# A change to a kernel

A Trainium2 kernel in Tile. Each change is traced through the code before it is run; then its result is given, and at the end why.

## The reference

~~~python
import numpy as np
import jax
import jax.numpy as jnp
def _softmax(x, axis=-1):
    return jax.nn.softmax(x, axis=axis)
def _gelu(x):
    return jax.nn.gelu(x, approximate=True)
def _silu(x):
    return jax.nn.silu(x)
def _sigmoid(x):
    return jax.nn.sigmoid(x)
def _layernorm(x, axis=-1, eps=1e-05):
    m = jnp.mean(x, axis=axis, keepdims=True)
    v = jnp.var(x, axis=axis, keepdims=True)
    return (x - m) / jnp.sqrt(v + eps)
def _scatter_add(tgt, idx, src, axis=0):
    return tgt.at[idx].add(src)
def _segment_sum(src, seg, n):
    return jax.ops.segment_sum(src, seg, n)
kernel_name = 'mk_xattn_seq_d1_seqx_r4_64a91f'
def setup_inputs(seed: int=0):
    np.random.seed(seed)
    _w = jnp.asarray
    def _rec_inputs():
        import jax
        import jax.numpy as jnp
        _rk = jax.random.key(seed)
        x = -0.000719 + 1.001 * jax.random.normal(jax.random.fold_in(_rk, 1), (16, 112, 320), jnp.float32)
        _lenS = 112 - jax.random.randint(jax.random.fold_in(_rk, 7), (16,), 0, max(1, 112 // 4) + 1, jnp.int32)
        _lenS2 = 375 - jax.random.randint(jax.random.fold_in(_rk, 8), (16,), 0, max(1, 375 // 4) + 1, jnp.int32)
        _ctx_2048P = jax.random.normal(jax.random.fold_in(_rk, 11), (16, 16, 512), jnp.float32)
        _ctx_2048c = jax.random.dirichlet(jax.random.fold_in(_rk, 511), 0.3 * jnp.ones((16,), jnp.float32), (16, 375))
        _ctx_2048t = jnp.einsum('bsk,bkd->bsd', _ctx_2048c, _ctx_2048P)
        _ctx_2048t = _ctx_2048t * jax.lax.rsqrt(jnp.mean(jnp.square(_ctx_2048t)) + 1e-12) * 0.953939
        ctx_2048 = 0.00257118 + 0.99863 * (_ctx_2048t + 0.3 * jax.random.normal(jax.random.fold_in(_rk, 611), (16, 375, 512), jnp.float32))
        fside_S_0 = jax.random.uniform(jax.random.fold_in(_rk, 12), (112,), jnp.float32, 0.0, 0.999706)
        return (x, ctx_2048, fside_S_0)
    x, ctx_2048, fside_S_0 = _rec_inputs()
    def _L0_xattn_setup():
        import jax, jax.numpy as jnp
        import numpy as np
        HEADS = 20
        NUM_TOKENS = 4
        IP_SCALE = 1.0
        SEM_SCALE = 0.5
        RESCALE = 1.0
        EPS = 1e-12
        def _l2norm(x, axis=-1):
            n = jnp.sqrt(jnp.sum(x * x, axis=axis, keepdims=True))
            return x / jnp.maximum(n, EPS)
        key = jax.random.key(seed)
        ks = jax.random.split(key, 10)
        B, S, C = (2, 256, 320)
        T, E = (81, 512)
        inp = {'hidden_states': jax.random.normal(ks[0], (B, S, C), jnp.float32), 'encoder_hidden_states': jax.random.normal(ks[1], (B, T, E), jnp.float32), 'spatial_mask': jax.random.uniform(ks[2], (S,), jnp.float32), 'W_q': jax.random.normal(ks[3], (C, C), jnp.float32) * C ** (-0.5), 'W_k': jax.random.normal(ks[4], (E, C), jnp.float32) * E ** (-0.5), 'W_v': jax.random.normal(ks[5], (E, C), jnp.float32) * E ** (-0.5), 'W_k_ip': jax.random.normal(ks[6], (E, C), jnp.float32) * E ** (-0.5), 'W_v_ip': jax.random.normal(ks[7], (E, C), jnp.float32) * E ** (-0.5), 'W_out': jax.random.normal(ks[8], (C, C), jnp.float32) * C ** (-0.5), 'b_out': jnp.zeros((C,), jnp.float32)}
        return inp
    _L0_xattn_all = _L0_xattn_setup()
    _L0_xattn_in = {k: v for k, v in _L0_xattn_all.items() if k in ('W_q', 'W_k', 'W_v', 'W_k_ip', 'W_v_ip', 'W_out', 'b_out')}
    del _L0_xattn_all
    return {'x': x, 'ctx_2048': ctx_2048, 'fside_S_0': fside_S_0, 'L0_xattn_W_q': _L0_xattn_in['W_q'], 'L0_xattn_W_k': _L0_xattn_in['W_k'], 'L0_xattn_W_v': _L0_xattn_in['W_v'], 'L0_xattn_W_k_ip': _L0_xattn_in['W_k_ip'], 'L0_xattn_W_v_ip': _L0_xattn_in['W_v_ip'], 'L0_xattn_W_out': _L0_xattn_in['W_out'], 'L0_xattn_b_out': _L0_xattn_in['b_out']}
def reference(x, ctx_2048, fside_S_0, L0_xattn_W_q, L0_xattn_W_k, L0_xattn_W_v, L0_xattn_W_k_ip, L0_xattn_W_v_ip, L0_xattn_W_out, L0_xattn_b_out):
    import jax
    import jax.numpy as jnp
    def _L0_xattn_ref(hidden_states, encoder_hidden_states, spatial_mask, W_q, W_k, W_v, W_k_ip, W_v_ip, W_out, b_out):
        import jax, jax.numpy as jnp
        import numpy as np
        HEADS = 20
        NUM_TOKENS = 4
        IP_SCALE = 1.0
        SEM_SCALE = 0.5
        RESCALE = 1.0
        EPS = 1e-12
        def _l2norm(x, axis=-1):
            n = jnp.sqrt(jnp.sum(x * x, axis=axis, keepdims=True))
            return x / jnp.maximum(n, EPS)
        B, S, C = hidden_states.shape
        H = HEADS
        Dh = C // H
        attn_scale = Dh ** (-0.5)
        residual = hidden_states
        text_ehs = encoder_hidden_states[:, :-NUM_TOKENS]
        ip_ehs = encoder_hidden_states[:, -NUM_TOKENS:]
        def heads(x):
            return x.reshape(B, -1, H, Dh).transpose(0, 2, 1, 3)
        q = heads(hidden_states @ W_q)
        k_t = heads(text_ehs @ W_k)
        v_t = heads(text_ehs @ W_v)
        scores_t = jnp.einsum('bhsd,bhtd->bhst', q, k_t) * attn_scale
        probs_t = jax.nn.softmax(scores_t, axis=-1)
        text_out = jnp.einsum('bhst,bhtd->bhsd', probs_t, v_t)
        text_out = text_out.transpose(0, 2, 1, 3).reshape(B, S, C)
        k_ip = heads(ip_ehs @ W_k_ip)
        v_ip = heads(ip_ehs @ W_v_ip)
        attn_scores = jnp.einsum('bhsd,bhnd->bhsn', q, k_ip) * attn_scale
        qsem = jnp.einsum('bhst,bte->bhse', probs_t, text_ehs)
        qsem = _l2norm(qsem)
        ip_n = _l2norm(ip_ehs)
        sem = jnp.einsum('bhse,bne->bhsn', qsem, ip_n)
        sem = jax.lax.stop_gradient(sem)
        fused = attn_scores + SEM_SCALE * sem
        probs_ip = jax.nn.softmax(fused, axis=-1)
        probs_ip = probs_ip * spatial_mask[None, None, :, None]
        ip_out = jnp.einsum('bhsn,bhnd->bhsd', probs_ip, v_ip)
        ip_out = ip_out.transpose(0, 2, 1, 3).reshape(B, S, C)
        out = text_out + IP_SCALE * ip_out
        out = out @ W_out + b_out
        out = out + residual
        return out / RESCALE
    x = _L0_xattn_ref(x, ctx_2048, fside_S_0, L0_xattn_W_q, L0_xattn_W_k, L0_xattn_W_v, L0_xattn_W_k_ip, L0_xattn_W_v_ip, L0_xattn_W_out, L0_xattn_b_out)
    return x
_drawn_inputs = setup_inputs
def setup_inputs(seed=0):
    import zlib
    import numpy as np
    out = dict(_drawn_inputs(seed))
    spreads = {'L0_xattn_b_out': (0.0, 0.1)}
    factors = {}
    for name, (base, spread) in spreads.items():
        noise = np.random.default_rng([zlib.crc32(name.encode()), seed]).standard_normal(out[name].shape)
        drawn = base * np.exp(spread * noise) if base else spread * noise
        out[name] = jnp.asarray(drawn.astype(out[name].dtype))
    for name, factor in factors.items():
        out[name] = (out[name] * factor).astype(out[name].dtype)
    return out
~~~

## The kernel

This version passes the check below.

~~~python
from contextlib import ExitStack
import concourse.bass as bass
import concourse.tile as tile
from concourse import mybir
from concourse.masks import make_identity
from concourse._compat import with_exitstack
F32 = mybir.dt.float32
F32R = mybir.dt.float32r
BF16 = mybir.dt.bfloat16
F16 = mybir.dt.float16
AF = mybir.ActivationFunctionType
ALU = mybir.AluOpType
AX = mybir.AxisListType
PSUM = bass.MemoryType.PSUM
S, C, E, H, DH = 112, 320, 512, 20, 16
TT, NI = 371, 4
TP = TT + 1
XW = NI + TP
EK = E // 128
HT = ((0, 0, 128, 0, 0, 8), (1, 0, 128, 64, 0, 8), (2, 0, 32, 0, 8, 2), (2, 32, 32, 64, 8, 2))
CK = ((0, 128), (1, 128), (2, 64))
T0 = (0, 116, 244)
TN = (116, 128, 127)
TE = (116, 244, 372)
US = 264
UO = DH + NI
UW = 2 * US + UO + TE[2]
MC = 4
NK = 2
MW = 72
LEAD = 11
STEP = 860.0
KR = 64
XO = C + KR
PW = TT
EPS = 1e-12
@with_exitstack
def xattn_kernel(ctx: ExitStack, tc: tile.TileContext, x, xT, cT, ipT, ipN, fs,
                 wq, wk, wvk, wki, wvi, wo, msk, one, out):
    nc = tc.nc
    NB = x.shape[0]
    NH = NB * H
    NTOK = ipN.shape[0]
    pe, act, dve, pool, sp = nc.tensor, nc.scalar, nc.vector, nc.gpsimd, nc.sync
    cp = ctx.enter_context(tc.tile_pool(name="cp", bufs=1))
    p1 = ctx.enter_context(tc.tile_pool(name="p1", bufs=1))
    p2 = ctx.enter_context(tc.tile_pool(name="p2", bufs=2))
    p3 = ctx.enter_context(tc.tile_pool(name="p3", bufs=3))
    dram = ctx.enter_context(tc.tile_pool(name="dram", bufs=1, space=bass.MemoryType.DRAM))
    psS = ctx.enter_context(tc.tile_pool(name="psS", bufs=2, space=PSUM))
    psT = ctx.enter_context(tc.tile_pool(name="psT", bufs=2, space=PSUM))
    psZ = ctx.enter_context(tc.tile_pool(name="psZ", bufs=2, space=PSUM))
    psM = psT
    psA = ctx.enter_context(tc.tile_pool(name="psA", bufs=2, space=PSUM))
    todo = {}
    now = [0]
    def at(delay, eng, fn):
        todo.setdefault((now[0] + delay, eng), []).append(fn)
    def run(eng):
        for fn in todo.pop((now[0], eng), []):
            fn()
    moves = []
    def restack(n=3):
        for _ in range(min(n, len(moves))):
            moves.pop(0)()
    def run_all():
        while todo:
            for eng in "avp":
                run(eng)
            restack(99)
            now[0] += 1
    class Chain:
        LAG = {"vv": 0, "va": 1, "vm": 2, "vp": 2, "av": 1, "am": 2, "aa": 0, "ma": 0, "mv": 0, "mm": 0,
               "pv": 2, "pp": 1, "pm": 1, "ap": 1, "mp": 1, "pa": 1, "vt": 1, "ta": 0}
        def __init__(self):
            self.ops, self.ready, self.last = [], 0, None
        def add(self, *ops):
            if not self.ops:
                self.last = None
            self.ops.extend(ops)
        def take(self, eng):
            if not self.ops or self.ops[0][0] != eng:
                return None
            if self.last and now[0] < self.last[1] + self.LAG[self.last[0] + eng]:
                return None
            op = self.ops.pop(0)
            op[1]()
            self.last = (eng, now[0])
            return op[2] if len(op) > 2 else 0
        def drain(self):
            while self.ops:
                self.ops.pop(0)[1]()
    mq, gq, dq = Chain(), Chain(), Chain()
    def trickle(n=1):
        for _ in range(n):
            for q in (mq, gq, dq):
                if q.take("v") is not None:
                    break
    banks = [(psA, "A"), (psZ, "Z"), (psS, "S"), (psT, "T")]
    def pA():
        banks.append(banks.pop(0))
        p, t = banks[-1]
        return p.tile([128, 512], F32, tag=t, name="pa")
    def pM():
        return psA.tile([128, 512], F32, tag="A", name="pm")
    pin = [False]
    def dma(q, dst, src):
        ins = q.dma_start(out=dst, in_=src)
        if pin[0]:
            tc.keep_in_program_order(ins)
    def pcopy(dst, src):
        pool.tensor_scalar(dst, src, 1.0, 1.0, ALU.mult, ALU.mult)
    def slot(u):
        return u[:, 0:3 * US].rearrange("p (k w) -> p k w", w=US)[:, :, 0:DH]
    ident = cp.tile([128, 128], F32, name="ident")
    make_identity(nc, ident)
    identh = cp.tile([128, 128], F16, name="identh")
    dve.tensor_copy(identh, ident)
    half = cp.tile([128, 5], F32, name="half")
    dve.memset(half, 0.5)
    KS = [cp.tile([128, H // 2, XW], F16, name=f"KS{i}") for i in range(NK)]
    QS = [cp.tile([128, H * S + 16], F16, name=f"QS{i}") for i in range(2)]
    QV = [t[:, 0:H * S].rearrange("p (h b s) -> p h b s", b=2, s=S) for t in QS]
    PL = [cp.tile([128, 3, 128], BF16, name=f"PL{i}") for i in range(4)]
    U = [[cp.tile([128, 2, UW], F32R, name=f"U{i}{j}") for j in range(2)] for i in range(2)]
    XX = [[cp.tile([128, EK, XO + XW], F32R, name=f"XX{i}{j}") for j in range(2)] for i in range(2)]
    PN = cp.tile([128, (LEAD + 2) * PW], F32, name="PN")
    Ub = [[cp.tile([128, UW], BF16, name=f"Ub{i}{j}") for j in range(2)] for i in range(2)]
    def ones(j):
        for p in (48, 112):
            dma(sp, KS[j][p:p + 3], one.rearrange("p (h t) -> p h t", t=XW))
    def fill_constants():
        for t in QS:
            dve.memset(t[:, H * S:], 0.0)
        for t in PL:
            dve.memset(t[:, :, S:128], 0.0)
        for i in range(2):
            dve.memset(U[i][0][:, :, UO + TE[0]:US].bitcast(F32), 0.0)
            dve.memset(Ub[i][0][:, UO + TE[0]:US], 0.0)
    def load(w, o, q=sp, k0=0, k1=9, buf=PN):
        rows, n = w.shape
        parts = []
        for k in range(k0, min(k1, -(-rows // 128)), 2):
            m = min(2, k1 - k, rows // 128 - k)
            raw = buf[:, o:o + max(m, 1) * n].rearrange("p (k c) -> p k c", c=n)
            o += 2 * n
            if m > 0:
                dma(q, raw[:, 0:m], w[128 * k:128 * (k + m)].rearrange("(k p) c -> p k c", p=128))
                parts.append((raw[:, 0:m], k, k + m, 128))
            else:
                r = rows - 128 * k
                dma(q, raw[0:r, 0], w[128 * k:rows])
                parts.append((raw[0:r, 0:1], k, k + 1, r))
        return parts
    def parts_of(parts, hi, lo, engs):
        for j, (raw, k0, k1, p) in enumerate(parts):
            e = engs[j]
            act.copy(hi[0:p, k0:k1], raw)
            e.tensor_tensor(lo[0:p, k0:k1], raw, hi[0:p, k0:k1].bitcast(F32), ALU.subtract)
    WQh, WQl = (cp.tile([128, 3, C], F32R, name=f"wq{j}") for j in range(2))
    WKh, WKl = (cp.tile([128, EK, 256], F32R, name=f"wk{j}") for j in range(2))
    WOh, WOl = (cp.tile([128, 3, C], F32R, name=f"wo{j}") for j in range(2))
    fst = cp.tile([S, 1], F32, name="fst")
    mskt = cp.tile([80, C], F16, name="mskt")
    iph = cp.tile([128, EK, NTOK], F32R, name="iph")
    ipl = cp.tile([128, EK, NTOK], F32R, name="ipl")
    kip = cp.tile([128, 2, 2, NTOK], F16, name="kip")
    kipr = cp.tile([128, NTOK], F16, name="kipr")
    vipd = dram.tile([NTOK, C], F32, name="vipd")
    def image_keys(ipTt, parts):
        for mt in range(3):
            ps = pA()
            n = 0
            for raw, k0, k1, _ in parts:
                for k in range(k0, k1):
                    pe.matmul(ps[:, 0:NTOK], raw[:, k - k0, 128 * mt:128 * mt + 128], ipTt[:, k], start=n == 0, stop=n == EK - 1)
                    n += 1
            if mt < 2:
                act.copy(kip[:, mt, 0], ps[:, 0:NTOK])
                dve.tensor_tensor(kip[:, mt, 1], ps[:, 0:NTOK], kip[:, mt, 0], ALU.subtract)
            else:
                act.copy(kipr, ps[:, 0:NTOK])
                dve.tensor_tensor(kipr[KR:128], ps[KR:128, 0:NTOK], kipr[KR:128], ALU.subtract)
    def image_norm(ipNt):
        ss = cp.tile([NTOK, 1], F32, name="ss")
        ipj = p2.tile([NTOK, E], F32, tag="V", name="ipj")
        dve.scalar_tensor_tensor(out=ipj, in0=ipNt, scalar=1.0, in1=ipNt, op0=ALU.mult, op1=ALU.mult, accum_out=ss)
        pool.tensor_tensor(ss, ss, half[0:NTOK, 0:1], ALU.pow)
        dve.tensor_scalar(ss, ss, EPS, None, ALU.max)
        dve.reciprocal(ss, ss)
        dve.tensor_scalar(ipj, ipNt, ss, None, ALU.mult)
        pt = pA()
        for k in range(EK):
            pe.transpose(pt[:, k * NTOK:(k + 1) * NTOK], ipj[:, k * 128:(k + 1) * 128], ident[0:NTOK, 0:NTOK])
        ptv = pt[:, 0:EK * NTOK].rearrange("p (k t) -> p k t", k=EK)
        act.copy(iph, ptv)
        dve.tensor_tensor(ipl, ptv, iph.bitcast(F32), ALU.subtract)
    def image_values(ipTt, parts):
        ps = pA()
        n = 0
        for raw, k0, k1, _ in parts:
            for k in range(k0, k1):
                ins = pe.matmul(ps[0:NTOK, 0:C], ipTt[:, k], raw[:, k - k0], start=n == 0, stop=n == EK - 1)
                if n == 0:
                    tc.keep_in_program_order(ins)
                n += 1
        vip = p1.tile([NTOK, C], F32, tag="xt", name="vip")
        act.copy(vip, ps[0:NTOK, 0:C])
        sp.dma_start(out=vipd, in_=vip)
    V, QP, RAW, XR, XS = {}, {}, {}, {}, {}
    NM, LS, IPS, ZT, QQ, RL, N2 = {}, {}, {}, {}, {}, {}, {}
    PF, PH, SP_, ZP, TPs = {}, {}, {}, {}, {}
    ready = set()
    seen = {"T": -1, "Z": -1, "K": -1, "R": -1, "U": -1, "M": -1}
    def fetch_ctx(b):
        for k in range(0, EK, 2):
            raw = p1.tile([128, 2, TP], F32, tag="craw", name="craw", bufs=2)
            dma(pool if b == 1 else sp, raw, cT[b, 128 * k:128 * k + 256].rearrange("(k p) t -> p k t", p=128))
            RAW[b, k], RAW[b, k + 1] = raw[:, 0], raw[:, 1]
    def fetch_x(g):
        w = min(2, NB - 2 * g) * S
        raw = p1.tile([128, 3, 2 * S], F32, tag="xr", name="xr")
        dma(sp, raw[:, :, 0:w], xT[:, 2 * g * S:2 * g * S + w].rearrange("(k p) t -> p k t", p=128))
        XR[g] = raw
    def qsplit(g):
        w = min(2, NB - 2 * g) * S
        raw = XR.pop(g)
        xh = p1.tile([128, 3, 2 * S], F32R, tag="xh", name="xh")
        xl = p1.tile([128, 3, 2 * S], F32R, tag="xl", name="xl")
        XS[g] = xh, xl
        for k0, k1, p in ((0, 2, 128), (2, 3, 64)):
            at(0, "a", lambda k0=k0, k1=k1, p=p: act.copy(xh[0:p, k0:k1, 0:w], raw[0:p, k0:k1, 0:w]))
            at(0, "v", lambda k0=k0, k1=k1, p=p: dve.tensor_tensor(
                xl[0:p, k0:k1, 0:w], raw[0:p, k0:k1, 0:w], xh[0:p, k0:k1, 0:w].bitcast(F32), ALU.subtract))
        at(0, "p", lambda: ready.add(("x", g)))
    open_ = [0]
    def close():
        open_[0] -= 1
    def qproj(g):
        w = min(2, NB - 2 * g) * S
        while ("x", g) not in ready:
            yield -1
        xh, xl = XS.pop(g)
        QP[g] = qp = p1.tile([128, 3, 2, 2 * S], F16, tag="qp", name="qp")
        for mt, m in CK:
            while open_[0] > 1:
                yield -1
            open_[0] += 1
            ps = pA()
            n = 0
            for k, p in CK:
                for a, b in ((WQh, xh), (WQl, xh), (WQh, xl)):
                    pe.matmul(ps[0:m, 0:w], a[0:p, k, 128 * mt:128 * mt + m], b[0:p, k, 0:w], start=n == 0, stop=n == 8)
                    n += 1
                    yield 105
            def evac(mt=mt, m=m, ps=ps):
                q1, q2 = (qp[0:m, mt, j, 0:w] for j in range(2))
                at(0, "a", lambda: act.activation(q1, ps[0:m, 0:w], AF.Copy, scale=0.25))
                at(0, "v", lambda: dve.scalar_tensor_tensor(out=q2, in0=ps[0:m, 0:w], scalar=0.25, in1=q1,
                                                            op0=ALU.mult, op1=ALU.subtract))
                at(0, "v", close)
            evac()
    def qstack(g):
        qp, w = QP[g], min(2, NB - 2 * g) * S
        assert seen["T"] >= H * (2 * g - 2) - 1
        for mt, p0, n, r0, h0, nh in HT:
            for r, c in enumerate((0, 0, 1)):
                moves.append(lambda mt=mt, p0=p0, n=n, r=r0 + 16 * r, c=c, h0=h0, nh=nh: sp.dma_start(
                    out=QS[g % 2][r:r + 16, 2 * S * h0:2 * S * (h0 + nh)].rearrange("p (h s) -> p h s", h=nh)[:, :, 0:w],
                    in_=qp[p0:p0 + n, mt, c, 0:w]))
    def split(b, k):
        Xh, Xl = (t[:, :, XO:XO + XW] for t in XX[b % 2])
        raw = RAW.pop((b, k))
        e, n = ((pool, "p") if k % 2 else (dve, "v"))
        at(0, "a", lambda: act.copy(Xh[:, k, NI:XW], raw))
        at(0, n, lambda: e.tensor_tensor(Xl[:, k, NI:XW], raw, Xh[:, k, NI:XW].bitcast(F32), ALU.subtract))
        if k == 0 and b > 0:
            image_columns(b)
        at(0, "p", lambda: ready.add((b, k)))
        if k == EK - 1 and b + 1 < NB:
            at(2, "p", lambda: fetch_ctx(b + 1))
    def image_columns(b):
        Xh, Xl = (t[:, :, XO:XO + XW] for t in XX[b % 2])
        at(0, "a", lambda: act.copy(Xh[:, :, 0:NI], iph[:, :, NI * b:NI * b + NI]))
        at(0, "v", lambda: dve.tensor_copy(Xl[:, :, 0:NI], ipl[:, :, NI * b:NI * b + NI].bitcast(F32)))
    def kvg(b):
        while seen["T"] < H * (b - NK + 1) - 1:
            yield -1
        XXh, XXl = XX[b % 2]
        Xh, Xl = (t[:, :, XO:XO + XW] for t in XX[b % 2])
        def stack(kps, mt, done):
            assert seen["T"] >= H * (b - NK + 1) - 1
            for mt_, p0, n, r0, h0, nh in HT:
                if mt_ != mt:
                    continue
                for r, c in ((0, 0), (2, 0), (1, 1)):
                    moves.append(lambda p0=p0, n=n, r=r0 + 16 * r, c=c, h0=h0, nh=nh: sp.dma_start(
                        out=KS[b % NK][r:r + 16, h0:h0 + nh, :], in_=kps[c][p0:p0 + n]))
            if done:
                moves.append(lambda: seen.update({done: b}))
        for mt in range(2):
            while open_[0] > 1:
                yield -1
            open_[0] += 1
            ps = pA()
            n = 0
            for k in range(EK):
                while (b, k) not in ready:
                    yield -1
                for a, x_ in ((WKh, Xh), (WKl, Xh), (WKh, Xl)):
                    pe.matmul(ps[:, 0:TP], a[:, k, 128 * mt:128 * mt + 128], x_[:, k, NI:XW], start=n == 0, stop=n == 11)
                    n += 1
                    yield 158
            def evac(mt=mt, ps=ps):
                kp = p2.tile([128, 2, XW], F16, tag="kp", name="kp")
                k1, k2 = (kp[:, j, NI:XW] for j in range(2))
                at(0, "a", lambda: act.copy(k1, ps[:, 0:TP]))
                at(0, "v", lambda: dve.tensor_tensor(k2, ps[:, 0:TP], k1, ALU.subtract))
                at(0, "v", close)
                at(0, "v", lambda: dve.tensor_copy(kp[:, :, 0:NI], kip[:, mt, :, NI * b:NI * b + NI]))
                at(0, "p", lambda: stack([kp[:, j] for j in range(2)], mt, "K" if mt else None))
            evac()
        yield 0
        while seen["Z"] < H * (b - 1) - 1:
            yield -1
        V[b] = Vt = p2.tile([128, 3, C], F32, tag="V", name="V")
        krt = p1.tile([128, 3, 2 * KR], F16, tag="krt", name="krt")
        u, ub = U[b % 2][0], Ub[b % 2][0]
        if b + 1 < NB:
            split(b + 1, 0)
        for t in range(3):
            if t == 1 and b % 2 and b + 1 < NB:
                qsplit((b + 1) // 2)
            if t == 2 and b % 2 and b + 1 < NB:
                yield from qproj((b + 1) // 2)
                at(1, "p", lambda: qstack((b + 1) // 2))
                if b + 3 < NB:
                    at(2, "p", lambda: fetch_x((b + 3) // 2))
            c0, w = NI + T0[t], NI + TE[t]
            for o, e in ((0, XO + w),) if t == 0 else ((XO, XO + w), (0, XO)):
                while open_[0] > 1:
                    yield -1
                open_[0] += 1
                ps = pA()
                n = 0
                for k in range(EK):
                    for a, x_ in ((Xh, XXh), (Xh, XXl), (Xl, XXh)):
                        pe.matmul(ps[:, 0:e - o], a[:, k, c0:c0 + 128], x_[:, k, o:e], start=n == 0, stop=n == 11)
                        n += 1
                        yield max((e - o) / 2.4, 107)
                def values(ps=ps):
                    kr = krt[:, t, 0:KR]
                    at(0, "a", lambda t=t: act.copy(Vt[:, t], ps[:, 0:C]))
                    at(0, "a", lambda: act.copy(kr, ps[:, C:XO]))
                    at(0, "v", lambda t=t: dve.tensor_tensor(krt[:, t, KR:2 * KR], ps[:, C:XO], kr, ALU.subtract))
                def gram(t=t, c0=c0, w=w, ps=ps[:, XO - o:e - o]):
                    s0 = US * t + DH
                    hi, lo = u[:, 0, s0:s0 + w], u[:, 1, s0:s0 + w]
                    for (d0, d1, sc) in ((0, c0, 1.0), (c0, w, 0.5)):
                        at(0, "a", lambda d0=d0, d1=d1, sc=sc: act.activation(hi[:, d0:d1], ps[:, d0:d1], AF.Copy, scale=sc))
                        at(0, "v", lambda d0=d0, d1=d1, sc=sc: dve.scalar_tensor_tensor(
                            out=lo[:, d0:d1], in0=ps[:, d0:d1], scalar=sc, in1=hi[:, d0:d1].bitcast(F32),
                            op0=ALU.mult, op1=ALU.subtract))
                    at(1, "p", lambda: pcopy(ub[:, s0:s0 + w], hi.bitcast(F32)))
                if o == 0:
                    values()
                if e > XO:
                    gram()
                at(0, "v", close)
            if b + 1 < NB:
                split(b + 1, t + 1)
        def last():
            slots_hi(H * b)
            slots_lo(H * b)
            pool.dma_start(out=U[b % 2][1], in_=u)
            sp.dma_start(out=Ub[b % 2][1], in_=ub)
            seen["U"] = b
        at(1, "p", last)
        at(0, "v", lambda: ready.add(("kr", b)))
        while ("kr", b) not in ready or open_[0] > 1:
            yield -1
        open_[0] += 1
        ps = psA.tile([128, 1024], F16, tag="A", name="pa")
        for t in range(3):
            pe.transpose(ps[:, T0[t]:TE[t]], krt[0:TE[t] - T0[t], t], identh[0:TE[t] - T0[t], 0:TE[t] - T0[t]])
            yield 55
        krp = p2.tile([128, 2, XW], F16, tag="kp", name="kp")[:, 0]
        at(0, "a", lambda: act.copy(krp[:, NI:XW], ps[:, 0:TP]))
        at(0, "v", close)
        at(0, "v", lambda: dve.tensor_copy(krp[:, 0:NI], kipr[:, NI * b:NI * b + NI]))
        at(0, "p", lambda: stack([krp[0:KR], krp[KR:128]], 2, "R"))
        yield 0
    def place(h):
        return 64 * (h % 2), h // 2
    joined, beside = [False], []
    M3 = [cp.tile([S, MW], F16, name=f"m3{i}") for i in range(2)]
    for t in M3:
        dve.memset(t, 0.0)
    def group(ins):
        if joined[0]:
            tc.keep_in_program_order(ins)
        joined[0] = True
    def scores_mm(i):
        b, h = divmod(i, H)
        SP_[i] = ps = psS.tile([128, 512], F32, tag="S", name="pss")
        r0, h2 = place(h)
        q0 = (2 * h2 + b % 2) * S
        group(pe.matmul(ps[:, 0:NI + TT], QS[b // 2 % 2][r0:r0 + 48, q0:q0 + 128], KS[b % NK][r0:r0 + 48, h2, 0:NI + TT],
                        start=True, stop=True))
    def scores_max(i):
        b, h = divmod(i, H)
        if h == 0:
            NM[b] = p3.tile([S, H], F32, tag="nm", name="nm")
            LS[b] = p3.tile([S, H], F32, tag="ls", name="ls")
        dve.tensor_reduce(NM[b][:, h:h + 1], SP_[i][0:S, NI:NI + TT], AX.X, ALU.max, negate=True)
        if h % MC == MC - 1:
            max_rows(i)
    def scores_ip(i):
        b, h = divmod(i, H)
        if h == 0:
            IPS[b] = p3.tile([S, H, NI], F32, tag="ips", name="ips")
        act.copy(IPS[b][:, h], SP_[i][0:S, 0:NI])
    def pn(i):
        o = i % (LEAD + 2) * PW
        return PN[0:S, o:o + TT]
    def scores_exp(i):
        b, h = divmod(i, H)
        act.activation(pn(i), SP_.pop(i)[0:S, NI:NI + TT], AF.Exp, bias=NM[b][:, h:h + 1],
                       accum_out=LS[b][:, h:h + 1])
    def max_rows(i):
        b, h = divmod(i, H)
        h0 = h - MC + 1
        nt = 2
        nmv = NM[b][:, h0:h0 + MC].rearrange("p (i t) -> p t i", t=nt)
        M3.append(M3.pop(0))
        m3 = M3[0]
        mv = m3[:, 0:3 * MC].rearrange("p (t j i) -> p t j i", t=nt, j=3)
        r = p2.tile([S, MC], F32, tag="mr", name="mr")
        rv = r.rearrange("p (t i) -> p t i", t=nt)
        mT = p2.tile([3 * MC, S], F16, tag="mT", name="mT")
        box = []
        def tr():
            t = TPs[beside[0]] if beside else psT.tile([128, 512], F32, tag="T", name="pt")
            box.append(t[:, 3 * S:512].bitcast(F16))
            group(pe.transpose(box[0][0:MW, 0:S], m3, identh[0:S, 0:S]))
        def ev():
            act.copy(mT, box[0][0:3 * MC, 0:S])
            n = MC // nt
            for t in range(nt):
                r0, h2 = place(h0 + t)
                sp.dma_start(out=QV[b // 2 % 2][r0 + 48:r0 + 51, h2:h2 + n, b % 2], in_=mT[3 * n * t:3 * n * (t + 1)])
            seen["M"] = i
        mq.add(("v", lambda: dve.tensor_copy(mv[:, :, 0], nmv)),
               ("v", lambda: dve.tensor_tensor(rv, nmv, mv[:, :, 0], ALU.subtract)),
               ("v", lambda: dve.tensor_copy(mv[:, :, 1], rv)),
               ("v", lambda: dve.tensor_tensor(mv[:, :, 2], rv, mv[:, :, 1], ALU.subtract)),
               ("t", tr), ("a", ev))
    def probs_mm(*hs):
        for i in hs:
            assert seen["M"] >= i
            seen["T"] = i
            TPs[i] = psT.tile([128, 512], F32, tag="T", name="pt")
        for k in range(3):
            for i in hs:
                b, h = divmod(i, H)
                r0, h2 = place(h)
                group(pe.matmul(TPs[i][:, k * S:(k + 1) * S], KS[b % NK][r0:r0 + 51, h2, NI + T0[k]:NI + T0[k] + 128],
                                QV[b // 2 % 2][r0:r0 + 51, h2, b % 2], start=True, stop=True))
        beside[:] = hs[-1:]
        mq.take("t")
        beside.clear()
    def probs_exp(i):
        PF[i] = pf = p2.tile([128, 3, S], F32, tag="pf", name="pf", bufs=3)
        act.activation(pf, TPs.pop(i)[:, 0:3 * S].rearrange("p (k s) -> p k s", k=3), AF.Exp)
    def probs_hi(i):
        ph = p2.tile([128, 3, S], F32R, tag="ph", name="ph", bufs=4)
        dve.tensor_copy(ph, PF[i])
        PH[i] = (ph, PL[i % 4])
    def probs_lo(i):
        ph, pl = PH[i]
        pool.tensor_tensor(pl[:, :, 0:S], PF.pop(i), ph.bitcast(F32), ALU.subtract)
    def slots_hi(i):
        b, h = divmod(i, H)
        u, ub = U[b % 2][i % 2], Ub[b % 2][i % 2]
        vs = V[b][:, :, DH * h:DH * h + DH]
        act.copy(slot(u[:, 0]), vs)
        act.copy(slot(ub), vs)
    def slots_lo(i):
        b, h = divmod(i, H)
        u = U[b % 2][i % 2]
        vs = V[b][:, :, DH * h:DH * h + DH]
        pool.tensor_tensor(slot(u[:, 1]), vs, slot(u[:, 0]).bitcast(F32), ALU.subtract)
    PLAN = (("l", 2), ("h0", 2), ("h0", 0), ("l", 1), ("h1", 2), ("h0", 1), ("h1", 1), ("h1", 0), ("l", 0))
    def mix_mm(i):
        b, h = divmod(i, H)
        ph, pl = PH.pop(i)
        seen["Z"] = i
        u, ub = U[b % 2][i % 2], Ub[b % 2][i % 2]
        ZP[i] = z = psZ.tile([128, 512], F32, tag="Z", name="pz")
        for n, (kind, k) in enumerate(PLAN):
            w, kk, c0 = UO + TE[k], TN[k], US * k
            st, sto = n == 0, n == len(PLAN) - 1
            if kind == "l":
                pe.matmul(z[:, 0:w], pl[0:kk, k], ub[0:kk, c0:c0 + w], start=st, stop=sto)
            else:
                pe.matmul(z[0:S, 0:w], ph[0:kk, k], u[0:kk, int(kind[1]), c0:c0 + w], start=st, stop=sto)
    def mix_out(i):
        b, h = divmod(i, H)
        if h == 0:
            QQ[b] = p2.tile([S, H], F32, tag="qq", name="qq")
        z = ZP.pop(i)
        jk = p1.tile([S, TT], BF16, tag="jk", name="jk")
        dve.scalar_tensor_tensor(out=jk, in0=z[0:S, UO:UO + TT], scalar=1.0, in1=pn(i),
                                 op0=ALU.mult, op1=ALU.mult, accum_out=QQ[b][:, h:h + 1])
        if h % 5 == 4:
            norm(b, h - 4)
    def mix_text(i):
        b, h = divmod(i, H)
        if h == 0:
            ZT[b] = p2.tile([S, H, UO], F32, tag="zt", name="zt")
        dve.tensor_copy(ZT[b][:, h], ZP[i][0:S, 0:UO])
    def norm(b, h0):
        if h0 == 0:
            RL[b] = p2.tile([S, H], F32, tag="rl", name="rl")
            N2[b] = p2.tile([S, H], F32, tag="n2", name="n2")
        hs = slice(h0, h0 + 5)
        rl, n2, ls, qq = RL[b][:, hs], N2[b][:, hs], LS[b][:, hs], QQ[b][:, hs]
        gq.add(("v", lambda: dve.reciprocal(rl, ls)),
               ("v", lambda: dve.scalar_tensor_tensor(out=n2, in0=qq, scalar=2.0, in1=rl, op0=ALU.mult, op1=ALU.mult)),
               ("v", lambda: dve.tensor_tensor(n2, n2, rl, ALU.mult)),
               ("v", lambda: dve.tensor_scalar(n2, n2, 0.0, None, ALU.max)),
               ("p", lambda: pool.tensor_tensor(n2, n2, half[0:S, 0:5], ALU.pow)))
    def finish(b):
        zt, ips, rl, n2 = ZT.pop(b), IPS.pop(b), RL.pop(b), N2.pop(b)
        fu = p1.tile([S, H, NI], F32, tag="fu", name="fu")
        m4 = p1.tile([S, H], F32, tag="m4", name="m4")
        xt = p1.tile([S, C], F32, tag="xt", name="xt")
        at_ = p1.tile([S, H, DH], F32, tag="at", name="at")
        atf = at_.rearrange("p h d -> p (h d)")
        vbd = p1.tile([80, C], F32, tag="vbd", name="vbd")
        pipT = p1.tile([80, S], F32, tag="pipT", name="pipT")
        ah = p1.tile([128, 3, S], F32R, tag="ah", name="ah")
        al = p1.tile([128, 3, S], F32R, tag="al", name="al")
        ps = {}
        def bc(t, n):
            return t.unsqueeze(2).to_broadcast((S, H, n))
        sp.dma_start(vbd, vipd[NI * b:NI * b + NI].unsqueeze(0).to_broadcast((H, NI, C)))
        sp.dma_start(xt, x[b])
        dve.memset(ah[64:65, 2].bitcast(F32), 1.0)
        dve.memset(al[64:65, 2].bitcast(F32), 0.0)
        def start():
            dve.tensor_tensor(at_, zt[:, :, 0:DH], bc(rl, DH), ALU.mult)
        def tr1():
            ps["t"] = pM()
            pe.transpose(ps["t"][0:80, 0:S], fu.rearrange("p h n -> p (h n)"), ident[0:S, 0:S])
        def imm():
            ps["i"] = pM()
            pe.matmul(ps["i"][0:S, 0:C], pipT, vbd, start=True, stop=True)
        def tr2():
            ps["a"] = pM()
            for k, p in CK:
                pe.transpose(ps["a"][0:p, k * S:(k + 1) * S], atf[:, 128 * k:128 * k + p], ident[0:S, 0:S])
        def src(k0, k1, p):
            return ps["a"][0:p, k0 * S:k1 * S].rearrange("p (k s) -> p k s", s=S)
        def ahi():
            act.copy(ah[:, 0:2], src(0, 2, 128))
            act.copy(ah[0:64, 2:3], src(2, 3, 64))
        def alo(k0, k1, p):
            dve.tensor_tensor(al[0:p, k0:k1], src(k0, k1, p), ah[0:p, k0:k1].bitcast(F32), ALU.subtract)
        def omm():
            ps["o"] = pM()
            n = 0
            for a, w in ((ah, WOh), (ah, WOl), (al, WOh)):
                for k, p in ((0, 128), (1, 128), (2, 65)):
                    pe.matmul(ps["o"][0:S, 0:C], a[0:p, k], w[0:p, k], start=n == 0, stop=n == 8)
                    n += 1
        def end():
            dve.tensor_tensor(xt, ps["o"][0:S, 0:C], xt, ALU.add)
            sp.dma_start(out[b], xt)
        tt, ts = dve.tensor_tensor, dve.tensor_scalar
        dq.add(
            ("v", start),
            ("p", lambda: pool.tensor_tensor(vbd, vbd, mskt, ALU.mult)),
            ("v", lambda: ts(n2, n2, EPS, None, ALU.max)),
            ("v", lambda: dve.reciprocal(n2, n2)),
            ("v", lambda: dve.scalar_tensor_tensor(out=n2, in0=n2, scalar=0.5, in1=rl, op0=ALU.mult, op1=ALU.mult)),
            ("v", lambda: tt(fu, zt[:, :, DH:UO], bc(n2, NI), ALU.mult)),
            ("v", lambda: tt(fu, fu, ips, ALU.add)),
            ("v", lambda: dve.tensor_reduce(m4, fu, AX.X, ALU.max)),
            ("v", lambda: tt(fu, fu, bc(m4, NI), ALU.subtract)),
            ("a", lambda: act.activation(fu, fu, AF.Exp)),
            ("v", lambda: dve.tensor_reduce(m4, fu, AX.X, ALU.add)),
            ("v", lambda: dve.reciprocal(m4, m4)),
            ("v", lambda: ts(m4, m4, fst, None, ALU.mult)),
            ("v", lambda: tt(fu, fu, bc(m4, NI), ALU.mult)),
            ("m", tr1, 110),
            ("a", lambda: act.copy(pipT, ps["t"][0:80, 0:S])),
            ("m", imm, 540),
            ("v", lambda: tt(atf, ps["i"][0:S, 0:C], atf, ALU.add)),
            ("m", tr2, 340),
            ("a", ahi),
            ("v", lambda: alo(0, 2, 128)),
            ("v", lambda: alo(2, 3, 64)),
            ("m", omm, 1200),
            ("v", end),
        )
    def scores(j):
        joined[0] = False
        scores_mm(j)
        scores_max(j)
        scores_ip(j)
        scores_exp(j)
        mq.drain()
    warm = Ub[1][1][:, 0:512]
    dve.memset(warm, 0.0)
    pw = psZ.tile([128, 512], F32, tag="Z", name="pw")
    for _ in range(9):
        pe.matmul(pw, warm[:, 0:128], warm, start=True, stop=True)
    fetch_x(0)
    rq = load(wq, 0)
    rk = load(wk, 2496, pool)
    fetch_ctx(0)
    ipNt = p2.tile([NTOK, E], F32, tag="V", name="ipNt")
    pool.dma_start(ipNt, ipN)
    ipTt = p1.tile([128, EK, NTOK], F32, tag="vbd", name="ipTt")
    pool.dma_start(ipTt, ipT.rearrange("(k p) t -> p k t", p=128))
    rki = load(wki, 960, pool)
    spare = KS[NK - 1].rearrange("p h t -> p (h t)").bitcast(F32)
    rv = load(wvk, 0, buf=spare)
    fill_constants()
    ones(0)
    qsplit(0)
    run_all()
    parts_of(rq, WQh, WQl, (dve, dve))
    for _ in qproj(0):
        run_all()
    run_all()
    qstack(0)
    late = moves[6:]
    del moves[6:]
    restack(99)
    parts_of(rk, WKh, WKl, (dve, dve))
    for k in range(EK):
        split(0, k)
    run_all()
    g0 = kvg(0)
    for _ in range(25):
        next(g0)
    image_keys(ipTt, rki)
    run_all()
    moves.extend(late)
    restack(99)
    pin[0] = True
    if NB > 2:
        fetch_x(1)
    image_norm(ipNt)
    image_columns(0)
    run_all()
    parts_of(rv, XX[0][0][:, :, 0:XO], XX[0][1][:, :, 0:XO], (dve, pool))
    for t, src_ in ((fst, fs), (mskt, msk)):
        dma(pool, t, src_)
    banks[:] = [(psA, "A"), (psZ, "Z")]
    j = 0
    for n, _ in enumerate(g0):
        run_all()
        if n >= 12 and n % 5 == 2 and j < min(LEAD, NH):
            scores(j)
            j += 1
    run_all()
    while j < min(LEAD, NH):
        scores(j)
        j += 1
    for k in range(EK):
        for j in range(2):
            pcopy(XX[1][j][:, k, 0:XO], XX[0][j][:, k, 0:XO].bitcast(F32))
    rvi = load(wvi, 0, buf=spare)
    ro = [load(wo, o, k0=k, k1=k + 1, buf=b_) for k, (b_, o) in enumerate(
        ((spare, 4 * C), (QS[NK - 1].bitcast(F32), 0), (Ub[1][1].bitcast(F32), 0)))]
    def prep_all():
        for b in range(1, NB):
            yield from kvg(b)
    a_gen = prep_all()
    banks[:] = [(psA, "A")]
    pin[0] = False
    joined[0] = False
    probs_mm(0, 1)
    for j in range(2):
        probs_exp(j)
        probs_hi(j)
        probs_lo(j)
    def force(what, b):
        if seen[what] < b:
            while seen[what] < b:
                if next(a_gen, -1) < 0:
                    for key in sorted(todo, key=lambda k: (k[0], "avp".index(k[1]))):
                        for fn in todo.pop(key):
                            fn()
                    restack(99)
    credit = 0.0
    base = now[0]
    for i in range(NH + LEAD):
        now[0] = base + i
        if i >= NH and not dq.ops:
            break
        b, h = divmod(i, H)
        if i < NH:
            if h == 0:
                force("U", b)
            if i % 2 == 0:
                ahead = [j for j in (i + LEAD, i + LEAD + 1) if j < NH]
                for j in ahead:
                    force("R" if j % H >= 16 else "K", j // H)
                joined[0] = False
                for j in ahead:
                    scores_mm(j)
                if i + 2 < NH:
                    probs_mm(i + 2, i + 3)
                else:
                    mq.take("t")
            credit += STEP
            while credit > 0:
                c = next(a_gen, -1)
                if c < 0:
                    credit = min(credit, 0.0)
                    break
                credit -= c
            c = dq.take("m")
            if c is not None:
                credit -= c
            mix_mm(i)
            if i == 0:
                image_values(ipTt, rvi)
        else:
            dq.take("m")
        mq.take("a")
        if h + 1 < H and i < NH:
            slots_hi(i + 1)
        if i % 2:
            for j in (i + LEAD - 1, i + LEAD):
                if j < NH:
                    scores_ip(j)
                    scores_exp(j)
        run("a")
        if i % 2 == 0 and i + 2 < NH:
            probs_exp(i + 2)
            probs_exp(i + 3)
        dq.take("a")
        trickle()
        if i < NH:
            mix_text(i)
            mix_out(i)
        trickle()
        if i + 2 < NH:
            probs_hi(i + 2)
        trickle()
        if i % 2 == 0:
            for j in (i + LEAD, i + LEAD + 1):
                if j < NH:
                    scores_max(j)
        trickle()
        run("v")
        trickle()
        if h + 1 < H and i < NH:
            slots_lo(i + 1)
        if i + 2 < NH:
            probs_lo(i + 2)
        run("p")
        if i < 3:
            parts_of(ro[i], WOh, WOl, (pool,))
        if i == 0:
            for j in range(1, NK):
                ones(j)
        restack()
        gq.take("p") is None and dq.take("p")
        if i < NH and h == H - 1:
            assert not dq.ops, len(dq.ops)
            gq.drain()
            finish(b)
    dq.drain()
def _layout(inputs):
    import numpy as np
    x = np.asarray(inputs["x"])
    ctx_ = np.asarray(inputs["ctx_2048"])
    NB = x.shape[0]
    g = lambda n: np.asarray(inputs["L0_xattn_" + n])
    text = ctx_[:, 0:TT]
    ip = ctx_[:, TT:].reshape(NB * NI, E)
    cT = np.concatenate([text, text[:, 0:TP - TT]], axis=1).transpose(0, 2, 1)
    perm = []
    for hs in (range(0, 16, 2), range(1, 16, 2), (16, 18), (17, 19)):
        perm += [h * DH + d for d in range(DH) for h in hs]
    perm = np.array(perm)
    msk = np.zeros((80, C), np.float16)
    for h in range(H):
        msk[NI * h:NI * h + NI, DH * h:DH * h + DH] = 1.0
    arrays = {
        "x": x, "xT": np.pad(x.reshape(NB * S, C).T, ((0, 64), (0, 0))), "cT": cT, "ipT": ip.T, "ipN": ip,
        "fs": np.asarray(inputs["fside_S_0"]).reshape(S, 1),
        "wq": g("W_q")[:, perm], "wk": g("W_k")[:, perm[0:256]],
        "wvk": np.concatenate([g("W_v"), g("W_k")[:, perm[256:]]], axis=1),
        "wki": g("W_k_ip")[:, np.concatenate([perm, perm[256:]])], "wvi": g("W_v_ip"), "wo": np.concatenate([g("W_out"), g("b_out").reshape(1, C)]),
        "msk": msk,
        "one": np.ones((3, H // 2 * XW), np.float16),
    }
    return {k: np.ascontiguousarray(v) for k, v in arrays.items()}
def kernel(**inputs):
    import concourse.bacc as _bacc
    from concourse.bass_utils import run_bass_kernel_spmd as _run
    nc = _bacc.Bacc("TRN2", target_bir_lowering=False, num_devices=1)
    arrays = _layout(inputs)
    args = [nc.dram_tensor(f"in_{n}", a.shape, mybir.dt.from_np(a.dtype), kind="ExternalInput").ap()
            for n, a in arrays.items()]
    out = nc.dram_tensor("out_0", arrays["x"].shape, F32, kind="ExternalOutput").ap()
    with tile.TileContext(nc, schedule_with_timeline_sim=True) as tc:
        xattn_kernel(tc, *args, out)
    r = _run(nc, [{f"in_{n}": a for n, a in arrays.items()}], core_ids=[0])
    return r.results[0]["out_0"]
~~~

## The check

Each version is built for the chip and then run in the instruction-level simulator with its race detector on. The run must end, and the outputs must be finite and agree with the reference within bounds. A version can fail by a data race, a semaphore race, a deadlock, NaN or inf, wrong values, a read of memory that it has not written, or a refusal by the build. The simulator fills memory that was never written with NaN and refuses most reads of bytes that still belong to an earlier tile. Tile gives a tile its slot at its first write; tiles of one tag take their slots in the order in which the code first writes them, while other ready work may be reordered; a deadlock over slots is found when the kernel is built.

## Change 1, to the kernel above

~~~diff
--- before.py
+++ after.py
@@ -212,10 +212,10 @@
     PF, PH, SP_, ZP, TPs = {}, {}, {}, {}, {}
     ready = set()
     seen = {"T": -1, "Z": -1, "K": -1, "R": -1, "U": -1, "M": -1}
-    def fetch_ctx(b):
+    def fetch_ctx(b, q=sp):
         for k in range(0, EK, 2):
             raw = p1.tile([128, 2, TP], F32, tag="craw", name="craw", bufs=2)
-            dma(pool if b == 1 else sp, raw, cT[b, 128 * k:128 * k + 256].rearrange("(k p) t -> p k t", p=128))
+            dma(q, raw, cT[b, 128 * k:128 * k + 256].rearrange("(k p) t -> p k t", p=128))
             RAW[b, k], RAW[b, k + 1] = raw[:, 0], raw[:, 1]
     def fetch_x(g):
         w = min(2, NB - 2 * g) * S
@@ -277,7 +277,7 @@
         if k == 0 and b > 0:
             image_columns(b)
         at(0, "p", lambda: ready.add((b, k)))
-        if k == EK - 1 and b + 1 < NB:
+        if k == EK - 1 and 0 < b < NB - 1:
             at(2, "p", lambda: fetch_ctx(b + 1))
     def image_columns(b):
         Xh, Xl = (t[:, :, XO:XO + XW] for t in XX[b % 2])
@@ -648,9 +648,12 @@
         next(g0)
     image_keys(ipTt, rki)
     run_all()
+    pin[0] = True
     moves.extend(late)
     restack(99)
-    pin[0] = True
+    fetch_ctx(1, pool)
+    rvi = load(wvi, (LEAD + 2) * PW - 4 * C)
+    ro = load(wo, 0, buf=spare)
     if NB > 2:
         fetch_x(1)
     image_norm(ipNt)
@@ -663,9 +666,14 @@
     j = 0
     for n, _ in enumerate(g0):
         run_all()
-        if n >= 12 and n % 5 == 2 and j < min(LEAD, NH):
+        if n >= 0 and (n - 0) % 3 == 0 and j < min(LEAD - 2, NH):
             scores(j)
             j += 1
+        if n == 30:
+            image_values(ipTt, rvi)
+            parts_of(ro, WOh, WOl, (pool, pool))
+            for m in range(1, NK):
+                ones(m)
     run_all()
     while j < min(LEAD, NH):
         scores(j)
@@ -673,9 +681,6 @@
     for k in range(EK):
         for j in range(2):
             pcopy(XX[1][j][:, k, 0:XO], XX[0][j][:, k, 0:XO].bitcast(F32))
-    rvi = load(wvi, 0, buf=spare)
-    ro = [load(wo, o, k0=k, k1=k + 1, buf=b_) for k, (b_, o) in enumerate(
-        ((spare, 4 * C), (QS[NK - 1].bitcast(F32), 0), (Ub[1][1].bitcast(F32), 0)))]
     def prep_all():
         for b in range(1, NB):
             yield from kvg(b)
@@ -728,8 +733,6 @@
             if c is not None:
                 credit -= c
             mix_mm(i)
-            if i == 0:
-                image_values(ipTt, rvi)
         else:
             dq.take("m")
         mq.take("a")
@@ -765,11 +768,6 @@
         if i + 2 < NH:
             probs_lo(i + 2)
         run("p")
-        if i < 3:
-            parts_of(ro[i], WOh, WOl, (pool,))
-        if i == 0:
-            for j in range(1, NK):
-                ones(j)
         restack()
         gq.take("p") is None and dq.take("p")
         if i < NH and h == H - 1:
~~~

### Trace

1. The hunks, in order.
 - `fetch_ctx(b, q=sp)`: the queue becomes an argument, with the same `craw` tag (2 slots).
 - `split`: the chained `fetch_ctx(b + 1)` now runs only for `0 < b < NB - 1`.
 - Prologue after `image_keys`: `pin[0] = True` moves up. `fetch_ctx(1, pool)`, `rvi = load(wvi, 3543)` into PN, and `ro = load(wo, 0, buf=spare)` into KS[1] are added.
 - The `g0` loop: scores start at n = 0, every third n, up to 9 heads. At n == 30 come `image_values`, `parts_of(ro, ...)` and `ones(1)`.
 - The old loads of `rvi` and `ro` after the loop are removed.
 - The main loop loses `image_values`, the three single-part `parts_of(ro[i], ...)` and `ones(j)`.

2. `fetch_ctx`. Could batch 1 lack its context, or be fetched twice? `split(0, 3)` used to schedule it; now 0 < 0 is false, so only the explicit call fetches it. `split(0, k)` for all k was executed by `run_all()` before `g0` started, so both `craw` slots have had their readers emitted. `RAW[1, k]` is first popped in `split(1, 0)`, called inside `kvg(0)` after the 25 `next(g0)` calls. `split(1, 3)` then schedules batch 2 with the default `sp`. The order holds.

3. `pin`. Between its new and old places, `moves.extend(late); restack(99)` uses `sp.dma_start` directly and not `dma`, so only the three new fetches become pinned. None of them waits on an instruction emitted after it: `craw` waits for the old splits, `spare` for the earlier load, and the PN columns of `rvi` have no earlier reader. No cycle arises from the printed lines.

4. `rvi` in PN. PN has (11 + 2) * 371 = 4823 columns. The offset is 4823 - 1280 = 3543, and wvi (512 rows, 320 columns) takes two pieces of 640, ending at 4823. Earlier tenants: rq at 0 to 960, rki at 960 + 4 * 384 = 2496, rk at 2496 + 4 * 256 = 3520. None overlaps. `pn(i)` slots 0 to 8 end at 9 * 371 = 3339, while slot 9 covers 3339 to 3710 and would hit `rvi`. The loop bound `LEAD - 2` = 9 stops at j = 8, and j = 9, 10 come after the loop. The new bound fits that layout.

5. Does n reach 30? The first 25 yields are 12 + 12 for the two `mt` passes and the `yield 0`. The rest is 12 (t = 0), 24 (t = 1), 24 (t = 2), at least one wait for `("kr", b)`, three transposes and a final `yield 0`, so about 65. n == 30 lies in t = 1, and `image_values` is emitted before scores 9 and 10 overwrite PN from 3339. That closes in the code.

6. Early scores, n = 0, 3, ..., 24. Heads 0 to 8 read `KS[0][r0:r0 + 48, h2]` with h2 at most 4, filled by the moves of mt 0 and 1. Their `evac` ran in the `run_all()` after `image_keys`, which wrote `kip`; `restack(99)` then emitted the DMAs. `QS[0]` is complete after the `late` moves. `ones(0)` preceded. PN slots 0 to 8 overwrite rq, rki and most of rk, whose readers (`parts_of(rq)`, `image_keys`, `parts_of(rk)`) are already emitted. Nothing is read before being written.

7. `ro` in `spare`. `spare` is KS[1] viewed as F32: 10 * 376 / 2 = 1880 columns. wo has 321 rows: k = 0 gives m = 2 at columns 0 to 640 on 128 partitions; k = 2 gives m = 0, r = 65, at columns 640 to 960 on partitions 0 to 64. The size fits. Who else lives there? `rv = load(wvk, 0, buf=spare)` put W_v and the last 64 key columns into columns 0 to 1536 (two pieces of 768). Question: has `rv` been read when `ro` is issued? Its only consumer is `parts_of(rv, XX[0][0][:, :, 0:XO], XX[0][1][:, :, 0:XO], (dve, pool))`, which stands after `image_norm(ipNt)`, `image_columns(0)` and `run_all()`. The new `ro = load(wo, 0, buf=spare)` stands before all three. In program order, then, the bytes are written by `rv`, overwritten by `ro`, and then read as `rv`.

8. Could the tracked dependencies save it? Both loads go through overlapping views of the same tile KS[1], so the later write is ordered after the earlier one, and the read in `parts_of(rv, ...)` is ordered after both writes. That is consistent and race free, but it delivers W_out. Column c of the first piece (k = 0, columns 0 to 384; k = 1, columns 384 to 768) is W_out for columns 0 to 640 on all partitions, then W_out row 256 onward or b_out on partitions 0 to 64 up to 768. The second piece (k = 2) is also damaged for 768 to 960 on partitions 0 to 64. So `XX[0][*][:, 0:2, 0:XO]` is almost wholly wrong.

9. Consequences. `XX[0]` columns 0 to XO give `Vt` and the residual keys `krt` (heads 16 to 19). `pcopy(XX[1][j][:, k, 0:XO], XX[0][j]...)` copies the same wrong weights, so every batch gets wrong V. The values are finite: W_out scales by 320 ** -0.5 and W_v by 512 ** -0.5, so the magnitudes are similar. Scores and `NM` use the same KS, so exponents stay bounded; the Gram part uses only context columns from XO on and is not altered. No NaN follows. The text output becomes attention over values projected by unrelated weights, an error of the order of the signal.

10. Remaining places. `parts_of(ro, WOh, WOl, (pool, pool))` has two parts for the two entries, both GpSimd, with 65 rows in the second, and reads `spare` before `ones(1)` rewrites KS[1]; its data are intact, as no write to `spare` falls between. The operands are SBUF, legal for GpSimd, which the Trainium skill bars only from PSUM. `image_values` takes one more `pA` tile while one kvg tile is open, in banks A and Z with two slots each; the copy out of each tile is emitted promptly, so no slot cycle appears. `vip` uses `xt`, released before `finish(0)`. QS[1] and Ub[1][1] lose temporary data only; `qstack(1)` and the `Ub` DMA write them before use.

11. Weighing: the only fault is certain on every schedule, because the order of writes and read on `spare` is program order. It neither blocks, races nor reads unwritten bytes; it replaces W_v by W_out. The forecast is a complete run with finite outputs that differ from the reference well beyond tolerance.

Verdict before the run: it gives wrong values (chance of passing: 3 in 100).

### Result

The version gave wrong values.

~~~text
output 0 (16, 112, 320): relative error 5.396e-01 (under 2e-2 is asked for); farthest at (4, 80, 85): 2.544010639190674 for -0.5048089623451233
~~~

## Trying a fix

Step 7 found this fault. The relative error of 5.396e-01, farthest at (4, 80, 85), is step 9's wrong V in every batch. The repair is to issue `ro` only after `parts_of(rv, ...)` has read `spare`, yet before the `g0` loop, which keeps the early load.

~~~diff
--- before.py
+++ after.py
@@ -654,5 +654,4 @@
     fetch_ctx(1, pool)
     rvi = load(wvi, (LEAD + 2) * PW - 4 * C)
-    ro = load(wo, 0, buf=spare)
     if NB > 2:
         fetch_x(1)
@@ -661,4 +660,5 @@
     run_all()
     parts_of(rv, XX[0][0][:, :, 0:XO], XX[0][1][:, :, 0:XO], (dve, pool))
+    ro = load(wo, 0, buf=spare)
     for t, src_ in ((fst, fs), (mskt, msk)):
         dma(pool, t, src_)
~~~

All four reads of `rv` now precede the write of `ro`, so `XX[0]` and its copy receive `wvk`. The pinned load waits only for earlier instructions and needs no new space. `parts_of(ro, ...)` at n == 30 still comes before `ones(1)`, and `rvi` in columns 3543 to 4823 is read before heads 9 and 10. The failing run was complete and race free, so the remaining risk is a second value error that the first one hid. Chance of passing: 93 in 100.

The patched version passed the check.

The pass confirms that the misplaced `ro` load caused the wrong values, and that the early loads and early scores work with `ro` in its new place. It cures the fault and gives up only a little: the `ro` load now waits for the reads of `rv`, though it still stands before the `g0` loop. No printed line shows another place to mend. The run does not prove each hunk alone, and the patched version was not run on a chip.

## Why change 1 failed

The deciding rule comes from the code: the last reader of a tile's old contents must be written before the next write to the same bytes of that tile, because Tile tracks the accesses in program order and keeps conflicting ones in the order written. Before the change, the `ro` loads stood after the whole `g0` loop, and so after `parts_of(rv, ...)`, which protected `spare`. A chip would follow the same order and be harmed (not run).

The trace in hindsight. Step 7 decided it and step 8 rightly excluded a race.

Step 11's "it replaces W_v by W_out" is too wide, as is step 9's "values projected by unrelated weights". Of the 1536 columns, 640 are overwritten on all partitions and 320 on only 65 of 128. Columns 960 to 1536 keep the true weights, so the slice k = 3 (1152 to 1536) is untouched and k = 2 is damaged only in its first 192 columns.

Step 3 leaves out `ones(1)`: moved to n == 30, it runs while `pin[0]` is still True, so its DMAs become pinned as well. Their data waits, like the pinned order, point to instructions written before them, so no cycle follows.

The counts 3543, 4823, 3339 and 65 hold on recount. The failing run bears out the forecast of finite, wrong values from a complete run. What steps 2 to 6 and 10 let pass is consistent with the patched version passing, since it keeps the pacing of every third n and the block at n == 30.

To carry over. When a load into a reused staging buffer is hoisted, find the last reader of the previous contents of the bytes that the load covers, and check that it is still written before the load. Dependency tracking keeps conflicting accesses in program order and so cannot restore the intended one.
